# A change to a kernel

A Trainium2 kernel in raw Bass. Each change is traced through the code before it is run; then its result is given, and at the end why.

## The inputs

From the reference program:

~~~python
kernel_name = 'mk_xattn_ffn_d2_seqx_r8_659a2a'
~~~

The reference program's inputs, by name, type and shape:

~~~text
x: float32 [16, 56, 256]
ctx_2048: float32 [16, 1500, 256]
L0_xattn_Wq: float32 [256, 256]
L0_xattn_bq: float32 [256]
L0_xattn_Wkv: float32 [256, 512]
L0_xattn_bkv: float32 [512]
L0_xattn_Wp: float32 [256, 256]
L0_xattn_bp: float32 [256]
L0_ffn_gate_w: float32 [256, 32]
L0_ffn_wg: float32 [32, 256, 96]
L0_ffn_wu: float32 [32, 256, 96]
L0_ffn_wd: float32 [32, 96, 256]
L0_ffn_sg: float32 [256, 192]
L0_ffn_su: float32 [256, 192]
L0_ffn_sd: float32 [192, 256]
L1_xattn_decay: float32 []
L1_xattn_W_in: float32 [256, 256]
L1_xattn_b_in: float32 [256]
L1_xattn_W_out: float32 [256, 256]
L1_xattn_b_out: float32 [256]
L1_xattn_gamma: float32 [256]
L1_xattn_beta: float32 [256]
L1_ffn_router_w: float32 [8, 256]
L1_ffn_w1: float32 [8, 352, 256]
L1_ffn_w2: float32 [8, 256, 176]
~~~

## The kernel

This version passes the check below. Parts that the changes do not touch are left out, as marked.

~~~python
import math
from contextlib import ExitStack
import concourse.bass as bass
from concourse import mybir
BATCH, SEQ, DIM = 16, 56, 256
TOK = BATCH * SEQ
LCTX = 1500
NKEY = BATCH * LCTX
HEADS, HDIM = 16, 16
P = 128
NC = DIM // P
TT = 2 * SEQ
NTT = TOK // TT
HALF = TOK // 2
TPH = HALF // TT
KT = 125
GEN = 4
NGEN = NKEY // (KT * GEN)
GK = KT * GEN
VGEN = 2 * GEN
CT = 24
CK = CT * KT
NCH = NKEY // CK
# ... lines 24 to 27 left out
PARTS = 3
HROWS = PARTS * HDIM
QROWS = HDIM + HROWS
SROWS = 6
MROWS = SROWS + HROWS
ROWS1 = 64
QUAD = 32
# ... lines 35 to 41 left out
WGROUP = 6
BANK = 512
# ... lines 44 to 50 left out
def build(nc, t):
    f32, bf16, f16 = mybir.dt.float32, mybir.dt.bfloat16, mybir.dt.float16
    ALU, ACT, AX = mybir.AluOpType, mybir.ActivationFunctionType, mybir.AxisListType
    pe, act, dve, pool, sp = nc.tensor, nc.scalar, nc.vector, nc.gpsimd, nc.sync
    ctx = ExitStack()
    stages = [ctx]
    def semaphore(name):
        return stages[-1].enter_context(nc.semaphore(name))
# ... lines 59 to 66 left out
    def sbuf(st, name, shape, dt=f32):
        return st.enter_context(nc.sbuf_tensor(name, shape, dt))
    def psum(st, name, shape, dt=f32):
        return st.enter_context(nc.psum_tensor(name, shape, dt))
    def scratch(name, shape, dt):
        return nc.dram_tensor(name, shape, dt, kind="Internal").ap()
    dve_wrote, pool_wrote, pe_wrote = semaphore("dve_wrote"), semaphore("pool_wrote"), semaphore("pe_wrote")
    def dve_done(ins):
        ins.then_inc(dve_wrote, 1)
        dve.wait_ge(dve_wrote, 1).then_inc(dve_wrote, -1)
    def pool_done(ins):
        ins.then_inc(pool_wrote, 1)
        pool.wait_ge(pool_wrote, 1).then_inc(pool_wrote, -1)
    def pe_done(ins):
        ins.then_inc(pe_wrote, 1)
        pe.wait_ge(pe_wrote, 1).then_inc(pe_wrote, -1)
    NROWS = HEADS * QROWS
# ... lines 84 to 88 left out
    attn_sums = scratch("attn_sums", (2, 2, DIM, HALF), f32)
    attn_z = scratch("attn_z", (4, HEADS, HALF), f32)
    def token_tiles(x):
        return x.rearrange("(t p) d -> p t d", p=TT)
    def bcast(vec, n):
        return vec.rearrange("(a n) -> a n", a=1).to_broadcast([n, vec.shape[0]])
    def halves_of(w):
        return w.rearrange("(c p) n -> p c n", p=P)
    ident = sbuf(ctx, "ident", [P, P])
    ident_b = sbuf(ctx, "ident_b", [P, P], bf16)
    resid = sbuf(ctx, "resid", [TT, NTT, DIM])
    v_scale = sbuf(ctx, "v_scale", [KT, DIM])
# ... lines 101 to 106 stand in the diff
    def constants():
        ident_ready, ident_b_ready, x_landed = semaphore("ident_ready"), semaphore("ident_b_ready"), semaphore("x_landed")
        def pool_program():
            pool_done(pool.memset(ident[:, :], 0.0))
            pool.affine_select(out=ident[:, :], in_=ident[:, :], compare_op=ALU.not_equal, fill=1.0, base=0,
                               pattern=[[-1, P]], channel_multiplier=1).then_inc(ident_ready, 1)
        def dve_program():
            dve.wait_ge(ident_ready, 1).then_inc(ident_ready, -1)
            dve.tensor_copy(ident_b[:, :], ident[:, :]).then_inc(ident_b_ready, 1)
# ... lines 116 to 118 left out
        def sp_program():
            sp.dma_start(resid[:, :, :], token_tiles(t["x"])).then_inc(x_landed, 16)
# ... lines 121 to 125 left out
    class LayerNorm:
# ... lines 127 to 132 left out
        def on_dve(self):
# ... lines 134 to 139 left out
            dve.tensor_scalar(self.std[:, :], self.mv[:, :, 1], EPS, None, ALU.add).then_inc(self.var_ready, 1)
# ... lines 141 to 159 left out
    def project_tokens(hT, w, ps, width=DIM):
        for i in range(NTT):
            for c in range(NC):
                last = pe.matmul(ps[:, i, 0:width], hT[:, c, i * TT:(i + 1) * TT], w[:, c, 0:width],
                                 start=(c == 0), stop=(c == NC - 1))
        return last
# ... lines 166 to 172 stand in the diff
        rest = sbuf(st, "q_rest", [TT, NTT, DIM])
        amax = sbuf(st, "q_amax", [TT, NTT * HEADS])
        scale = sbuf(st, "q_scale_sb", [TT, NTT * HEADS])
        parts = sbuf(st, "q_parts", [TT, NTT, HEADS, QROWS], bf16)
        rows = sbuf(st, "q_rows_sb", [P, NROWS // P, TOK], bf16)
        ps = psum(st, "ps_q", [P, 4, BANK])
        psp = ps[0:TT, :, :].rearrange("p b (i n) -> p (b i) n", n=DIM)
# ... lines 180 to 187 left out
        def sp_program():
            sp.dma_start(wq[:, :, :], halves_of(t["L0_xattn_Wq"])).then_inc(wq_landed, 16)
            sp.dma_start(bq[:, :], bcast(t["L0_xattn_bq"], TT)).then_inc(bq_landed, 16)
# ... lines 191 to 194 left out
            sp.dma_start(q_rows.rearrange("(b r) n -> r b n", r=P), rows[:, :, :]).then_inc(q_stored, 16)
# ... lines 196 to 198 left out
        def pe_program():
            pe.wait_ge(h_ready, 1).then_inc(h_ready, -1)
            transpose_tokens(h, ps).then_inc(h_turned, 1)
            pe.wait_ge(wq_landed, 16).then_inc(wq_landed, -16)
            pe.wait_ge(hT_ready, 1).then_inc(hT_ready, -1)
            project_tokens(hT, wq, psp).then_inc(q_ready, 1)
# ... lines 205 to 267 left out
    NBLK = NROWS // P
    def keys_and_values():
        st = ExitStack()
# ... lines 271 to 279 left out
        rows = [sbuf(st, f"krows{u}", [P, NBLK, GK], bf16) for u in range(2)]
# ... lines 281 to 333 left out
            def project(u):
                pe.wait_ge(cx_ld[u], 16).then_inc(cx_ld[u], -16)
                for i in range(GEN):
                    pe.wait_ge(kv_bank_free, 1).then_inc(kv_bank_free, -1)
                    for c in range(NC):
                        last = pe.matmul(psk[:, i, :], cx[u][:, c, i * KT:(i + 1) * KT], wkv[:, c, :],
                                         start=(c == 0), stop=(c == NC - 1))
                    last.then_inc(kv_ready, 1)
# ... lines 342 to 408 left out
        def act_program():
            def store_rows(n, u):
# ... lines 411 to 418 left out
                act.dma_start(k_rows.rearrange("(b p) n -> p b n", p=P)[:, :, bass.ds(n * GK, GK)],
                              rows[u][:, :, :]).then_inc(rows_out[u], 16)
            def step(n, g, s, load, more, before):
                u = s % 2
                act.wait_ge(kq_ready, 1).then_inc(kq_ready, -1)
                act.activation(part(0, u), by_head(kq[u]), ACT.Copy).then_inc(high_ready, 1)
                act.wait_ge(rest_ready, 1).then_inc(rest_ready, -1)
                act.activation(part(1, u), by_head(rest[u]), ACT.Copy).then_inc(mid_ready, 1)
# ... lines 427 to 440 left out
        pool_program()
# ... lines 442 to 447 stand in the diff
    UNITS = NQB * NPIECE
    SCORES = NCH * UNITS
    EARLY = (1, 0, 1, 0, 1, 1, 0, 1, 1, 1, 1, 1)
    STEPS = NCH * CT
    MAIN = STEPS - len(EARLY)
    TURNED = len(EARLY) // 2
    SCALED, WHOLE = (5, 8), (SLOTS + 2, SLOTS + 5)
    VTILES = CT // 2
    VCOLS = CT * HDIM // 2
    def attention():
        st = ExitStack()
# ... lines 459 to 470 left out
        zeros = sbuf(st, "zeros", [KT, HALF], bf16)
        sq = sbuf(st, "sq", [QB, NQB, HEADS])
        unit_max = sbuf(st, "unit_max", [QB, NQB, NCH * NPIECE])
# ... lines 474 to 480 stand in the diff
        t_parts = sbuf(s1st, "t_parts", [KT, PARTS, HEADS, NKEY // KT], bf16)
# ... lines 482 to 492 stand in the diff
        w_out = sbuf(st, "w_out", [P, NC, DIM])
# ... lines 494 to 500 stand in the diff
        ps_t = [x[:, :].bitcast(bf16).rearrange("p (i k) -> p i k", k=P) for x in ps2]
# ... lines 502 to 508 left out
                             "q1_ld", "q1_free", "q2_ld", "q2_free", "cb_ld", "cb_free"))
# ... lines 510 to 523 stand in the diff
            def next(self):
                self.used += 1
                return ps1[self.used % self.banks]
        def pieces(step, second, more):
# ... lines 528 to 532 left out
            lo = sum(EARLY[:step - MAIN])
# ... lines 534 to 548 left out
        def sp_program():
            def load_queries(h, y):
                sp.wait_ge(q1_free[y], 1).then_inc(q1_free[y], -1)
                for i in range(PARTS):
                    lo = ROWS1 + i * HDIM
                    sp.dma_start(q1[y][lo:lo + HDIM, :], q_rows[bass.ds(h * QROWS, HDIM), :]).then_inc(q1_ld[y], 16)
# ... lines 555 to 562 left out
            def load_second(h, j, u):
                sp.wait_ge(k2_free[u], 1).then_inc(k2_free[u], -1)
                for i in range(PARTS):
                    lo = SROWS + i * HDIM
# ... lines 567 to 573 left out
            def load_pair(h, j, u):
                sp.wait_ge(k1_free[u], 1).then_inc(k1_free[u], -1)
                for i in range(PARTS):
                    lo = ROWS1 + SROWS + i * HDIM
# ... lines 578 to 592 left out
            def load_context(b, u):
                sp.wait_ge(cb_free[u], 1).then_inc(cb_free[u], -1)
                sp.dma_start(cb[u][:, :, :], ctxT[:, :, bass.ds(b * LCTX, LCTX)]).then_inc(cb_ld[u], 16)
            def load_summary_weights():
                with nc.allow_non_contiguous_dma(reason="a bias as columns, once"):
                    sp.dma_start(b_in[:, :], t["L1_xattn_b_in"].rearrange("(c p) -> p c", p=P)).then_inc(bias_landed, 16)
# ... lines 599 to 604 stand in the diff
                    sp.dma_start(attn_sums[c // 2, c % 2, bass.ds(h * HDIM, HDIM), :],
                                 av[c * QUAD:c * QUAD + HDIM, :]).then_inc(av_stored, 16)
                    sp.dma_start(attn_z[c, bass.ds(h, 1), :], av[c * QUAD + HDIM:c * QUAD + WIDE, :])\
                      .then_inc(av_stored, 16)
            def head(h1, h2, finished, y, more):
                def chunk(j, u, head_start, last):
# ... lines 611 to 620 left out
                        load_pair(h2, j, u)
                    if h1 is not None and j == 1:
# ... lines 623 to 628 stand in the diff
                        if head_start:
                            load_summary_weights()
                if h2 is not None and finished is None:
                    sp.wait_ge(t_stored, 16 * SROWS).then_inc(t_stored, -16 * SROWS)
                over_chunks(chunk)
# ... lines 634 to 641 stand in the diff
                sp.wait_ge(k1_free[u], 1).then_inc(k1_free[u], -1)
                sp.wait_ge(k2_free[u], 1).then_inc(k2_free[u], -1)
                sp.wait_ge(cb_free[u], 1).then_inc(cb_free[u], -1)
        def pe_program():
            turn = Turn()
# ... lines 647 to 654 left out
            def score(i, g, u, y):
                pe.matmul(score_bank(i, g, False)[:, 0:HALF], k2[u][:, i * KT:i * KT + P],
                          q2[y][:, g * HALF:(g + 1) * HALF], start=True, stop=True,
                          tile_position=(0, 0)).then_inc(s2_ready, 1)
# ... lines 659 to 664 left out
            def score_pair(i, u, y):
                rows = slice(ROWS1, ROWS1 + MROWS)
                pe.matmul(score_bank(i, 0, True)[:, 0:HALF], k2[u][:, i * KT:i * KT + P], q2[1 - y][:, 0:HALF],
                          start=True, stop=True, tile_position=(0, 0)).then_inc(s2_ready, 1)
                pe.matmul(score_bank(i, 1, True)[:, 0:HALF], k1[u][rows, i * KT:i * KT + P], q1[y][rows, HALF:],
                          start=True, stop=True, tile_position=(ROWS1, 0)).then_inc(pair_ready, 1)
            def piece(n, y):
                j, at, b = n // UNITS, n % UNITS // NQB, n % NQB
                u = j % 2
                ps = turn.next()
# ... lines 675 to 682 left out
            def sums(i, u, part, head_end=False):
                lo, hi = part * QUART, (part + 1) * QUART
                if part == 0:
                    pe.wait_ge(r_ready, 2).then_inc(r_ready, -2)
                    if i == 0:
                        pe.wait_ge(zt_ready, 1).then_inc(zt_ready, -1)
                for s in range(2):
                    words = r[(i + s) % SLOTS][:, :, :].bitcast(f16)
                    for g in range(2):
                        c = (2 * s + g) * QUAD
                        last = pe.matmul(psav[c:c + HDIM, lo:hi], vt[u][:, i + s, :], words[:, g, 2 * lo:2 * hi:2],
                                         start=False, stop=False, skip_group_check=True, tile_position=(0, c))
                if part == 1:
                    last.then_inc(r_free, 2)
                for s in range(2):
                    for g in range(2):
                        c = (2 * s + g) * QUAD
                        last = pe.matmul(psav[c:c + WIDE, lo:hi], zt[u][0:ONES_ROW + 1, i + s, :],
                                         e[(i + s) % SLOTS][0:ONES_ROW + 1, g, lo:hi],
                                         start=False, stop=False, skip_group_check=True, tile_position=(0, c))
                if head_end:
                    pe_done(last)
                    pe.sem_inc(e_free, 2)
                    pe.sem_inc(sums_done, 1)
                elif part == 1:
                    last.then_inc(e_free, 2)
            def sums_read():
                pe.wait_ge(av_ready, 1).then_inc(av_ready, -1)
                pe.sem_inc(av_kept, 1)
# ... lines 712 to 715 left out
            def shift_rows(places):
                pe.wait_ge(shift_ready, 1).then_inc(shift_ready, -1)
                for lo in (0, 4):
                    ps = turn.next()
                    pe.wait_ge(s1_free, 1).then_inc(s1_free, -1)
# ... lines 721 to 725 left out
            def turn_t_rows(n):
# ... lines 727 to 730 left out
                for i in range(8):
                    part, b = divmod(n * 8 + i, TB)
# ... lines 733 to 735 left out
            def sum_values(u, half):
                pe.wait_ge(vt_ready, 1).then_inc(vt_ready, -1)
                flat = vt[u][:, :, :].rearrange("p t d -> p (t d)")
                ps = turn.next()
# ... lines 740 to 745 stand in the diff
                    at = i - LAG - (1 - i % 2)
# ... lines 747 to 756 left out
                def chunk(j, u, head_start, last):
# ... lines 758 to 765 left out
                    for i in range(CT) if not first else ():
                        if i < 2 and head_start:
                            for w, g in (((CT - 2, 1),), ((CT - 1, 0), (CT - 1, 1)))[i]:
                                exponentials(w, g, 1 - u, y, True)
                        else:
# ... lines 771 to 776 stand in the diff
                    for i in range(CT) if first else ():
                        todo = pieces(j * CT + i, second, more)
# ... lines 779 to 802 left out
                if not first:
                    pe.wait_ge(s1_free, 4).then_inc(s1_free, -1)
# ... lines 805 to 807 left out
                if not second:
# ... lines 809 to 835 stand in the diff
                    act.wait_ge(sk_ld[u], 16).then_inc(sk_ld[u], -16)
# ... lines 837 to 840 left out
                for g in range(2):
                    ready = pair_ready if both and g == 1 else s2_ready
                    act.wait_ge(ready, 1).then_inc(ready, -1)
                    act.activation(e[i % SLOTS][0:KT, g, :], score_bank(i, g, both)[0:KT, 0:HALF], ACT.Exp,
                                   scale=sk[u][:, i:i + 1]).then_inc(e_wrote, 1)
            def copy_t_rows(n):
                act.wait_ge(t_turned, 1).then_inc(t_turned, -1)
                part, b = divmod(n * 8, TB)
                act.activation(t_rows_sb[:, part, b:b + 8, :], ps_t[n % 3][:, :, 0:KT], ACT.Copy).then_inc(t_wrote, 1)
# ... lines 850 to 855 left out
            def copy_sums():
                act.wait_ge(sums_done, 1).then_inc(sums_done, -1)
                act.wait_ge(av_stored, 128).then_inc(av_stored, -128)
                act.activation(av[:, :], psav[:, 0:HALF], ACT.Copy).then_inc(av_ready, 1)
# ... lines 860 to 878 left out
        def dve_program():
# ... lines 880 to 907 left out
            def shift_rows(y, pair):
                for lo, hi in ((0, BANK), (BANK, TOK)):
                    ps = turn.next()
                    dve.wait_ge(shift_turned, 1).then_inc(shift_turned, -1)
                    if pair:
                        rows = slice(ROWS1, ROWS1 + SROWS)
                        dve_done(dve.tensor_copy(q1[1 - y][rows, lo:hi], ps[rows, 0:hi - lo]))
                    copied = dve.tensor_copy(q2[y][0:SROWS, lo:hi], ps[0:SROWS, 0:hi - lo])
                    copied.then_inc(s1_free, 1) if lo == 0 else dve_done(copied)
                dve.sem_inc(s1_free, 1)
                dve.sem_inc(q2_ready, 1)
            def value_sums(u, half):
                ps = turn.next()
# ... lines 921 to 923 left out
                if half == 0:
                    copied.then_inc(s1_free, 1)
                else:
                    dve_done(copied)
                    dve.sem_inc(s1_free, 1)
                    dve.sem_inc(zt_ready, 1)
            def value_scales():
                dve.wait_ge(v_all_ready, 1).then_inc(v_all_ready, -1)
                dve_done(dve.tensor_scalar(v_scale[:, :], v_all[:, :], 1.0 / QMAX, TINY, ALU.mult, ALU.max))
                dve.reciprocal(v_inv[:, :], v_scale[:, :]).then_inc(v_inv_ready, 1)
            def weights():
# ... lines 935 to 940 left out
            def weigh_context(b, u):
                dve.wait_ge(cb_ld[u], 16).then_inc(cb_ld[u], -16)
                for c in range(NC):
                    dve_done(dve.tensor_tensor_reduce(out=prod[:, :], in0=cb[u][:, c, :], in1=keep[:, :], scale=1.0,
                                                      scalar=0.0, op0=ALU.mult, op1=ALU.add,
# ... lines 946 to 951 stand in the diff
                    summed = value_steps(j, second, more) if (last if not second else first or not last) else ()
                    if not first:
                        if head_start:
                            turn.banks = 3
                            weights()
                        weigh_context(j * 2, 0)
                        weigh_context(j * 2 + 1, 1)
# ... lines 959 to 964 stand in the diff
                            high_part()
                        if first and step == MAIN + 3:
# ... lines 967 to 984 left out
            dve.sem_inc(s1_free, 4)
# ... lines 986 to 991 stand in the diff
            dve.tensor_scalar(b_in[:, :], b_in[:, :], wsum[:, 0:1], None, ALU.mult).then_inc(b_in_ready, 1)
            dve.wait_ge(x_sum_ready, 1).then_inc(x_sum_ready, -1)
            for m in range(NC):
                last = dve.tensor_scalar(mean[:, m, :], ps1[0][:, m * BATCH:(m + 1) * BATCH], b_in[:, m:m + 1], 1.0 / LCTX,
# ... lines 996 to 1002 stand in the diff
                if i % 2 == 0:
                    pool.wait_ge(r_free, 2).then_inc(r_free, -2)
                pool.tensor_scalar(r[i % SLOTS][:, :, :], e[i % SLOTS][0:KT, :, :], 1.0, HALFWORD, ALU.mult, ALU.add)\
                    .then_inc(r_ready, 1)
            def scaled_values(h, half):
                if half == 0:
                    pool.wait_ge(vr_ld, 16).then_inc(vr_ld, -16)
                part = vr[:, half * VTILES:(half + 1) * VTILES, :]
# ... lines 1011 to 1013 left out
            def whole_values(u, half):
                if half == 0:
                    pool.wait_ge(v_free[u], 1).then_inc(v_free[u], -1)
                tiles = slice(half * VTILES, (half + 1) * VTILES)
# ... lines 1018 to 1028 left out
            def scale_parts():
                high, mid, low = (t_parts[:, i, :, :].rearrange("p h t -> p t h") for i in range(PARTS))
                pool_done(pool.tensor_copy(high, k_inv[:, :, :]))
                pool_done(pool.tensor_tensor(k_inv[:, :, :], k_inv[:, :, :], high, ALU.subtract))
                pool_done(pool.tensor_copy(mid, k_inv[:, :, :]))
                pool.tensor_tensor(low, k_inv[:, :, :], mid, ALU.subtract).then_inc(t_ready, 1)
# ... lines 1035 to 1040 stand in the diff
                pool_done(pool.memset(k2[u][:, CK:], 0.0))
                pool_done(pool.memset(k1[u][ROWS1:, CK:], 0.0))
                pool_done(pool.memset(zt[u][:, :, :], 0.0))
                pool_done(pool.memset(zt[u][:, :, HDIM:], 1.0))
                pool_done(pool.affine_select(out=zt[u][:, :, HDIM:], in_=zt[u][:, :, HDIM:], compare_op=ALU.is_ge,
                                             fill=0.0, base=KT - 1, pattern=[[0, CT]], channel_multiplier=-1))
# ... lines 1047 to 1070 left out
    class Experts:
# ... lines 1072 to 1081 left out
                semaphore(n + tag) for n in ("sel_ready", "cparts_ready", "comb_turned", "comb_ready", "gate_full",
                                             "w_full", "up_full", "gate_ready", "w_read", "hid_ready", "dn_done"))
# ... lines 1084 to 1106 left out
        def on_pe(self, hT, used=None):
# ... lines 1108 to 1114 left out
            def spread(x, n, g):
                lo = self.tiles[x][0]
# ... lines 1117 to 1132 left out
            def turn_weights():
                pe.wait_ge(self.parts_ready, 1).then_inc(self.parts_ready, -1)
                for i in range(NTT):
# ... lines 1136 to 1142 stand in the diff
                if g == 0 and x % WGROUP == 0:
                    pe.wait_ge(self.w_ld[x // WGROUP], 32).then_inc(self.w_ld[x // WGROUP], -32)
# ... lines 1145 to 1150 left out
                inner(ffn.ps_up, x, n, g, P).then_inc(self.up_full, 1)
# ... lines 1152 to 1157 stand in the diff
                before = h, x, n, g
# ... lines 1159 to 1161 left out
        def on_act(self):
            ffn = self.ffn
            for h, x, n, g in self.halves():
                act.wait_ge(self.gate_full, 1).then_inc(self.gate_full, -1)
                act.activation(ffn.gate[0:n, :], ffn.ps_gate[0:n, 0:HALF], ACT.Silu).then_inc(self.gate_ready, 1)
# ... lines 1167 to 1209 left out
    def over_tokens(v, width):
        return v[:, :].rearrange("p (o d) -> p o d", o=1).to_broadcast([TT, NTT, width])
    def per_token(v, width):
# ... lines 1213 to 1225 stand in the diff
        psp = psb[0:TT, :, :].rearrange("p b (i n) -> p (b i) n", n=DIM)
# ... lines 1227 to 1274 stand in the diff
        def act_program():
            norm.on_act()
            act.wait_ge(pad_ready, 1).then_inc(pad_ready, -1)
            act.wait_ge(gated, 1).then_inc(gated, -1)
# ... lines 1279 to 1303 stand in the diff
            dve.memset(comb[:, :, N_EXP0:], 1.0)
# ... lines 1305 to 1319 left out
    def second_block(st, h, hT, ps, psb, experts, used):
# ... lines 1321 to 1329 left out
        psp = psb[0:TT, :, :].rearrange("p b (i n) -> p (b i) n", n=DIM)
# ... lines 1331 to 1334 left out
        rw_landed, gb_landed, sel_ready, summed = (
# ... lines 1336 to 1368 left out
        def dve_program():
# ... lines 1370 to 1379 left out
            copy_transposed(hT, ps).then_inc(hT_ready, 1)
# ... lines 1381 to 1398 left out
        dve_program()
# ... lines 1400 to 1408 stand in the diff
        first, second = Experts(st, "0", N_ALL0, F0, ffn), Experts(st, "1", N_EXP1, F1, ffn)
        first_block(st, h, hT, ps, psb, first, tiles_used)
        second_block(st, h, hT, ps, psb, second, tiles_used)
# ... lines 1412 to 1414 left out
    sp.dma_start(token_tiles(t["out"]), resid[:, :, :]).then_inc(out_stored, 16)
    sp.wait_ge(out_stored, 16).then_inc(out_stored, -16)
    ctx.close()
def kernel(**inputs):
# ... lines 1419 to 1422 left out
    def tiles(w, n):
# ... lines 1424 to 1457 left out
~~~

## The check

Each version is built for the chip and then run in the instruction-level simulator with its race detector on. The run must end, and the outputs must be finite and agree with the reference within bounds. A version can fail by a data race, a semaphore race, a deadlock, NaN or inf, wrong values, a read of memory that it has not written, or a refusal by the build. The simulator fills memory that was never written with NaN and refuses most reads of bytes that still belong to an earlier tile.

## Change 1, to the kernel above

~~~diff
--- before.py
+++ after.py
@@ -101,6 +101,9 @@
     summary = sbuf(ctx, "summary", [BATCH, DIM])
     v_inv = sbuf(ctx, "v_inv", [KT, DIM])
     v_amax = sbuf(ctx, "v_amax", [KT, DIM])
+    av = sbuf(ctx, "av", [P, HALF])
+    hT = sbuf(ctx, "hT", [P, NC, TOK])
+    wp = sbuf(ctx, "wp", [P, NC, DIM])
     key_st = ExitStack()
     k_scale = sbuf(key_st, "k_scale", [KT, HEADS, NKEY // KT])
     k_inv = sbuf(key_st, "k_inv", [KT, NKEY // KT, HEADS])
@@ -166,7 +169,6 @@
     def queries():
         st = ExitStack()
         h = sbuf(st, "h", [TT, NTT, DIM])
-        hT = sbuf(st, "hT", [P, NC, TOK])
         wq = sbuf(st, "wq", [P, NC, DIM])
         bq = sbuf(st, "bq", [TT, DIM])
         q = sbuf(st, "q", [TT, NTT, DIM])
@@ -442,6 +444,9 @@
         act_program()
         st.close()
     stage(keys_and_values)
+    psA = psum(ctx, "ps_sweep1", [P, 4, BANK])
+    LAST = (HEADS - 1) % (P // HDIM) * HDIM
+    SPREAD = {(NCH - 2, 4): (0, 0), (NCH - 2, 12): (0, 1), (NCH - 1, 4): (1, 0), (NCH - 1, 12): (1, 1)}
     SLOTS = 8
     LAG = 5
     QUART = HALF // 2
@@ -474,7 +479,15 @@
         run_max = sbuf(st, "run_max", [QB, NQB])
         shift = sbuf(st, "shift", [QB, NQB])
         shift_parts = sbuf(st, "shift_parts", [QB, NQB, SROWS], bf16)
-        av = sbuf(st, "av", [P, HALF])
+        z = sbuf(st, "attn_z_sb", [HEADS - 1, 4, HALF])
+        raw = sbuf(st, "attn_raw", [P, 4, HALF])
+        attn_last = sbuf(st, "attn_last", [QUAD + HDIM, HALF])
+        wp_last = sbuf(st, "wp_last", [QUAD + HDIM, DIM])
+        bp = sbuf(st, "bp", [TT, DIM])
+        head_sel = sbuf(st, "head_sel", [HEADS, DIM])
+        one = sbuf(st, "one", [1, 1])
+        fold = sbuf(st, "fold", [P, 2, HDIM])
+        fold_z = sbuf(st, "fold_z", [P, 2, HDIM])
         decay = sbuf(st, "decay", [P, 1])
         s1st = ExitStack()
         TB = HEADS * NKEY // KT // P
@@ -482,11 +495,11 @@
         t_rows_sb = sbuf(s1st, "t_rows_sb", [P, PARTS, TB, KT], bf16)
         s1st.close()
         keep = sbuf(st, "keep", [P, LCTX])
-        ones_c = sbuf(st, "ones_c", [P, LCTX])
+        ones_c = raw[:, :, :].rearrange("p a n -> p (a n)")[:, 0:LCTX]
         weight = sbuf(st, "weight", [P, LCTX])
         wsum = sbuf(st, "wsum", [P, 1])
         cb = [sbuf(st, f"cb{u}", [P, NC, LCTX]) for u in range(2)]
-        prod = sbuf(st, "prod", [P, LCTX])
+        prod = weight
         csum = sbuf(st, "csum", [P, NC])
         ctx_sum = sbuf(st, "ctx_sum", [P, NC, BATCH])
         w_in = sbuf(st, "w_in", [P, NC, DIM])
@@ -494,7 +507,8 @@
         b_in = sbuf(st, "b_in", [P, NC])
         b_out = sbuf(st, "b_out", [BATCH, DIM])
         mean = sbuf(st, "mean_state", [P, NC, BATCH])
-        ps1 = [psum(st, f"ps_sweep1_{i}", [P, BANK]) for i in range(4)]
+        ps1 = [psA[:, i, :] for i in range(4)]
+        psp = psA[0:TT, :, :].rearrange("p b (i n) -> p (b i) n", n=DIM)
         ps2 = [psum(st, f"ps_sweep2_{i}", [P, BANK]) for i in range(3)]
         psav = psum(st, "ps_av", [P, BANK])
         last_banks = (ps2[0], ps1[3], ps2[1], ps2[2])
@@ -510,14 +524,20 @@
         e_wrote = semaphore("e_wrote")
         s2_ready, s1_ready, s1_free = (semaphore(n) for n in ("s2_ready", "s1_ready", "s1_free"))
         pair_ready = semaphore("pair_ready")
+        z_landed, raw_landed, raw_free, wp_landed, wp_last_landed, bp_landed = (
+            semaphore(n) for n in ("z_landed", "raw_landed", "raw_free", "wp_landed", "wp_last_landed", "bp_landed"))
+        z_ready, z_spread, scales_turned, wp_ready, wp_scaled, heads_ready = (
+            semaphore(n) for n in ("z_ready", "z_spread", "scales_turned", "wp_ready", "wp_scaled", "heads_ready"))
+        fold_ready, z_folded, av_folded, last_ready = (
+            semaphore(n) for n in ("fold_ready", "z_folded", "av_folded", "last_ready"))
         e_ready, e_free, r_ready, r_free = (semaphore(n) for n in ("e_ready", "e_free", "r_ready", "r_free"))
         ones_ready, decay_landed, decay_ready = (semaphore(n) for n in ("ones_ready", "decay_landed", "decay_ready"))
         shift_ready, shift_turned, q2_ready = (semaphore(n) for n in ("shift_ready", "shift_turned", "q2_ready"))
         sums_done, av_ready, av_kept, av_stored = (
             semaphore(n) for n in ("sums_done", "av_ready", "av_kept", "av_stored"))
         bias_landed, w_landed, sq_landed = semaphore("bias_landed"), semaphore("w_landed"), semaphore("sq_landed")
-        b_in_ready, x_sum_ready, mean_ready, proj_ready = (
-            semaphore(n) for n in ("b_in_ready", "x_sum_ready", "mean_ready", "proj_ready"))
+        b_in_ready, x_sum_ready, mean_ready, proj_ready, summary_ready = (
+            semaphore(n) for n in ("b_in_ready", "x_sum_ready", "mean_ready", "proj_ready", "summary_ready"))
         class Turn:
             def __init__(self):
                 self.used, self.banks = 0, 4
@@ -599,6 +619,17 @@
                 sp.dma_start(b_out[:, :], bcast(t["L1_xattn_b_out"], BATCH)).then_inc(bias_landed, 16)
                 sp.dma_start(w_in[:, :, :], halves_of(t["W_inT"])).then_inc(w_landed, 16)
                 sp.dma_start(w_out[:, :, :], halves_of(t["W_outT"])).then_inc(w_landed, 16)
+            def load_sums_half(c):
+                rows = P if c == 0 else LAST
+                for i in range(4):
+                    sp.dma_start(raw[0:rows, i, :], attn_sums[i // 2, i % 2, c * P:c * P + rows, :])\
+                      .then_inc(raw_landed, 16)
+            def load_kept_sums():
+                sp.wait_ge(av_stored, 128)
+                sp.dma_start(z[:, :, :], attn_z[:, 0:HEADS - 1, :].rearrange("g h n -> h g n")).then_inc(z_landed, 16)
+                load_sums_half(0)
+                sp.dma_start(wp[:, :, :], halves_of(t["L0_xattn_Wp"])).then_inc(wp_landed, 16)
+                sp.dma_start(bp[:, :], bcast(t["L0_xattn_bp"], TT)).then_inc(bp_landed, 16)
             def store_sums(h):
                 sp.wait_ge(av_kept, 1).then_inc(av_kept, -1)
                 for c in range(4):
@@ -623,6 +654,8 @@
                         load_scaled_queries(h1, y)
                     if finished is not None and j == 2:
                         store_sums(finished)
+                    if h1 is None and j == 4:
+                        load_kept_sums()
                     if h1 is None:
                         load_context(j * 2, 0)
                         load_context(j * 2 + 1, 1)
@@ -634,8 +667,11 @@
             sp.dma_start(decay[:, :], bcast(t["L1_xattn_decay"], P)).then_inc(decay_landed, 16)
             sp.dma_start(sq[:, :, :], q_scale.rearrange("(b p) h -> p b h", p=QB)).then_inc(sq_landed, 16)
             over_heads(head)
-            store_sums(HEADS - 1)
-            sp.wait_ge(av_stored, 128).then_inc(av_stored, -128)
+            sp.wait_ge(raw_free, 1).then_inc(raw_free, -1)
+            load_sums_half(1)
+            sp.wait_ge(wp_scaled, 1).then_inc(wp_scaled, -1)
+            for g in range(2):
+                sp.dma_start(wp_last[g * QUAD:g * QUAD + HDIM, :], wp[LAST:P, NC - 1, :]).then_inc(wp_last_landed, 16)
             for u in range(2):
                 sp.wait_ge(q1_free[u], 1).then_inc(q1_free[u], -1)
                 sp.wait_ge(q2_free[u], 1).then_inc(q2_free[u], -1)
@@ -740,6 +776,45 @@
                 pe.wait_ge(s1_free, 1).then_inc(s1_free, -1)
                 pe.matmul(ps[3 * QUAD:, 0:VCOLS], less[:, :], flat[:, half * VCOLS:(half + 1) * VCOLS],
                           start=True, stop=True, tile_position=(0, 3 * QUAD)).then_inc(vs_ready, 1)
+            def turn_scales():
+                ps = turn.next()
+                pe.wait_ge(s1_free, 1).then_inc(s1_free, -1)
+                for c in range(NC):
+                    last = pe.matmul(ps[:, c:c + 1], v_scale[0:1, c * P:(c + 1) * P], one[:, :], start=True, stop=True)
+                last.then_inc(scales_turned, 1)
+            def spread_z(c, g):
+                rows = P if c == 0 else LAST
+                ps = turn.next()
+                if (c, g) == (0, 0):
+                    pe.wait_ge(z_ready, 1).then_inc(z_ready, -1)
+                pe.wait_ge(s1_free, 1).then_inc(s1_free, -1)
+                pe.matmul(ps[0:rows, 0:HALF], head_sel[0:HEADS - 1, c * P:c * P + rows], z[:, g, :],
+                          start=True, stop=True).then_inc(z_spread, 1)
+            def project(tiles):
+                for i in tiles:
+                    if i % 2 == 0:
+                        pe.matmul(psA[0:TT, i // 2, 0:HALF], zeros[:, 0:TT], zeros[:, :], start=True, stop=True)
+                        pe.matmul(psA[0:TT, i // 2, HALF:], zeros[:, 0:TT], zeros[:, 0:BANK - HALF], start=True, stop=True)
+                    for c in range(NC):
+                        rows = P if c == 0 else LAST
+                        pe.matmul(psp[:, i, :], hT[0:rows, c, i * TT:(i + 1) * TT], wp[0:rows, c, :],
+                                  start=False, stop=False, skip_group_check=True)
+            def project_last():
+                pe.wait_ge(fold_ready, 1).then_inc(fold_ready, -1)
+                pe.wait_ge(av_ready, 1).then_inc(av_ready, -1)
+                for weights, ps, ready in ((fold_z, ps2[0], z_folded), (fold, ps2[1], av_folded)):
+                    for g in range(2):
+                        last = pe.matmul(ps[g * QUAD:g * QUAD + HDIM, 0:HALF], weights[:, g, :], av[:, :],
+                                         start=True, stop=True, tile_position=(0, g * QUAD))
+                    last.then_inc(ready, 1)
+                pe.wait_ge(wp_last_landed, 32).then_inc(wp_last_landed, -32)
+                pe.wait_ge(last_ready, 1).then_inc(last_ready, -1)
+                for i in range(NTT):
+                    rows = slice(i // TPH * QUAD, i // TPH * QUAD + HDIM)
+                    last = pe.matmul(psp[:, i, :], attn_last[rows, i % TPH * TT:(i % TPH + 1) * TT], wp_last[rows, :],
+                                     start=False, stop=False, skip_group_check=True,
+                                     tile_position=(i // TPH * QUAD, 0))
+                pe_done(last)
             def head(h1, h2, finished, y, more):
                 first, second = h1 is not None, h2 is not None
                 def step_sums(i, u, head_start):
@@ -771,6 +846,10 @@
                             for g in range(2):
                                 paired_exponentials((i - 2) % CT, g, u if i >= 2 else 1 - u, y, last and i >= 2)
                         score_pair(i, u, y)
+                        if (j, i) == (NCH - 2, 0):
+                            turn_scales()
+                        if (j, i) in SPREAD:
+                            spread_z(*SPREAD[j, i])
                         step_sums(i, u, head_start)
                         if i in summed:
                             sum_values(1 - u, summed.index(i))
@@ -809,27 +888,37 @@
                     pe.wait_ge(ones_ready, 1).then_inc(ones_ready, -1)
             pe.wait_ge(less_ready, 1).then_inc(less_ready, -1)
             over_heads(head)
-            for i in (CT - 2, CT - 1):
+            def last_exponentials(i):
                 for g in range(2):
                     paired_exponentials(i, g, 1, 0, True)
-            sums(CT - 6, 1, 1)
-            for i in (CT - 4, CT - 2):
-                for part in range(2):
-                    sums(i, 1, part, head_end=(i == CT - 2 and part == 1))
-            sums_read()
-            pe.wait_ge(s1_free, 3).then_inc(s1_free, -3)
             pe.wait_ge(w_landed, 32).then_inc(w_landed, -32)
             pe.wait_ge(b_in_ready, 1).then_inc(b_in_ready, -1)
+            pe.wait_ge(s1_free, 3).then_inc(s1_free, -3)
             for m in range(NC):
                 for c in range(NC):
                     last = pe.matmul(ps1[0][:, m * BATCH:(m + 1) * BATCH], w_in[:, c, m * P:(m + 1) * P], ctx_sum[:, c, :],
                                      start=(c == 0), stop=(c == NC - 1))
             last.then_inc(x_sum_ready, 1)
+            last_exponentials(CT - 2)
+            sums(CT - 6, 1, 1)
             pe.wait_ge(mean_ready, 1).then_inc(mean_ready, -1)
             for c in range(NC):
                 last = pe.matmul(ps1[1][0:BATCH, 0:DIM], mean[:, c, :], w_out[:, c, :],
                                  start=(c == 0), stop=(c == NC - 1))
             last.then_inc(proj_ready, 1)
+            last_exponentials(CT - 1)
+            pe.wait_ge(heads_ready, 1).then_inc(heads_ready, -1)
+            pe.wait_ge(wp_ready, 1).then_inc(wp_ready, -1)
+            sums(CT - 4, 1, 0)
+            project((4, 5))
+            sums(CT - 4, 1, 1)
+            project((6, 7))
+            pe.wait_ge(summary_ready, 1).then_inc(summary_ready, -1)
+            project((0, 1))
+            sums(CT - 2, 1, 0)
+            project((2, 3))
+            sums(CT - 2, 1, 1, head_end=True)
+            project_last()
         def act_program():
             def scores(i, u, v_used, both):
                 if i == 0:
@@ -946,6 +1035,58 @@
                                                       accum_out=csum[:, c:c + 1]))
                 dve.sem_inc(cb_free[u], 1)
                 dve_done(dve.tensor_copy(ctx_sum[:, :, bass.ds(b, 1)], csum[:, :].rearrange("p (c o) -> p c o", o=1)))
+            def invert_z():
+                dve.wait_ge(z_landed, 16).then_inc(z_landed, -16)
+                dve_done(dve.tensor_tensor(z[:, 0:2, :], z[:, 0:2, :], z[:, 2:4, :], ALU.add))
+                for i in range(4):
+                    part = z[:, i // 2, i % 2 * QUART:(i % 2 + 1) * QUART]
+                    last = dve.reciprocal(part, part)
+                last.then_inc(z_ready, 1)
+            def scale_projection():
+                ps = turn.next()
+                dve.wait_ge(wp_landed, 16).then_inc(wp_landed, -16)
+                dve.wait_ge(scales_turned, 1).then_inc(scales_turned, -1)
+                for c in range(NC):
+                    last = dve.tensor_tensor(wp[:, c, :], wp[:, c, :], ps[:, c:c + 1].to_broadcast([P, DIM]), ALU.mult)
+                dve_done(last)
+                dve.sem_inc(s1_free, 1)
+                dve.sem_inc(wp_ready, 1)
+                dve.sem_inc(wp_scaled, 1)
+            def add_steps(c):
+                rows = P if c == 0 else LAST
+                dve.wait_ge(raw_landed, 64).then_inc(raw_landed, -64)
+                dve_done(dve.tensor_tensor(raw[0:rows, 0:2, :], raw[0:rows, 0:2, :], raw[0:rows, 2:4, :], ALU.add))
+            def normalise(c, g):
+                rows = P if c == 0 else LAST
+                ps = turn.next()
+                dve.wait_ge(z_spread, 1).then_inc(z_spread, -1)
+                dve_done(dve.tensor_tensor(hT[0:rows, c, g * HALF:(g + 1) * HALF], raw[0:rows, g, :], ps[0:rows, 0:HALF],
+                                           ALU.mult))
+                dve.sem_inc(s1_free, 1)
+                if (c, g) == (0, 1):
+                    dve.sem_inc(raw_free, 1)
+            def add_bias():
+                dve.wait_ge(bp_landed, 16).then_inc(bp_landed, -16)
+                dve_done(dve.tensor_tensor(resid[:, :, :], resid[:, :, :], bp[:, :].rearrange("p (o d) -> p o d", o=1)
+                                           .to_broadcast([TT, NTT, DIM]), ALU.add))
+            def kept_sums(j, i):
+                if (j, i) == (NCH - 3, 8):
+                    invert_z()
+                if (j, i) == (NCH - 2, 0):
+                    scale_projection()
+                if j >= NCH - 2 and i == 2:
+                    add_steps(j - (NCH - 2))
+                if (j, i) in SPREAD:
+                    normalise(*SPREAD[j, i])
+                if (j, i) == (NCH - 1, CT - 1):
+                    dve.sem_inc(heads_ready, 1)
+                    add_bias()
+            def last_head():
+                dve.wait_ge(z_folded, 1).then_inc(z_folded, -1)
+                dve_done(dve.reciprocal(attn_last[:, :], ps2[0][0:QUAD + HDIM, 0:HALF]))
+                dve.wait_ge(av_folded, 1).then_inc(av_folded, -1)
+                dve.tensor_tensor(attn_last[:, :], attn_last[:, :], ps2[1][0:QUAD + HDIM, 0:HALF], ALU.mult)\
+                   .then_inc(last_ready, 1)
             def head(h1, h2, finished, y, more):
                 first, second = h1 is not None, h2 is not None
                 def chunk(j, u, head_start, last):
@@ -959,6 +1100,8 @@
                     for i in range(CT):
                         step = j * CT + i
                         todo = pieces(step, second, more) if first else []
+                        if not first:
+                            kept_sums(j, i)
                         if first and step == MAIN:
                             head_max(h1)
                         if first and step == MAIN + 1:
@@ -986,6 +1129,13 @@
             dve.sem_inc(e_free, SLOTS)
             dve.sem_inc(r_free, SLOTS)
             dve.sem_inc(av_stored, 128)
+            for g in range(2):
+                lo = g * QUAD
+                dve.tensor_tensor(fold[:, g, :], ident[:, lo:lo + HDIM], ident[:, lo + 2 * QUAD:lo + 2 * QUAD + HDIM], ALU.add)
+                lo += HDIM
+                last = dve.tensor_tensor(fold_z[:, g, :], ident[:, lo:lo + 1].to_broadcast([P, HDIM]),
+                                         ident[:, lo + 2 * QUAD:lo + 2 * QUAD + 1].to_broadcast([P, HDIM]), ALU.add)
+            last.then_inc(fold_ready, 1)
             dve.wait_ge(sq_landed, 16).then_inc(sq_landed, -16)
             over_heads(head)
             dve.wait_ge(bias_landed, 32).then_inc(bias_landed, -32)
@@ -996,7 +1146,8 @@
                                          ALU.add, ALU.mult)
             last.then_inc(mean_ready, 1)
             dve.wait_ge(proj_ready, 1).then_inc(proj_ready, -1)
-            dve_done(dve.tensor_tensor(summary[:, :], ps1[1][0:BATCH, 0:DIM], b_out[:, :], ALU.add))
+            dve.tensor_tensor(summary[:, :], ps1[1][0:BATCH, 0:DIM], b_out[:, :], ALU.add).then_inc(summary_ready, 1)
+            last_head()
         def pool_program():
             def rounded(i):
                 pool.wait_ge(e_ready, 1).then_inc(e_ready, -1)
@@ -1035,6 +1186,12 @@
             pool.memset(less[:, 0:QUAD - 3], 0.0)
             pool.memset(less[:, QUAD - 2:], 0.0)
             pool.memset(less[:, QUAD - 3:QUAD - 2], -1.0).then_inc(less_ready, 1)
+            pool_done(pool.memset(one[:, :], 1.0))
+            pool_done(pool.memset(head_sel[:, :], 1.0))
+            pool_done(pool.affine_select(out=head_sel[:, :], in_=head_sel[:, :], compare_op=ALU.is_ge, fill=0.0,
+                                         base=0, pattern=[[1, DIM]], channel_multiplier=-HDIM))
+            pool_done(pool.affine_select(out=head_sel[:, :], in_=head_sel[:, :], compare_op=ALU.is_ge, fill=0.0,
+                                         base=HDIM - 1, pattern=[[-1, DIM]], channel_multiplier=HDIM))
             scale_parts()
             pool_done(pool.memset(zeros[:, :], 0.0))
             for u in range(2):
@@ -1136,7 +1293,6 @@
                     last = pe.transpose(ffn.ps_turn[0:self.rows, i * TT:(i + 1) * TT],
                                         self.parts[:, i, :, :].rearrange("p e r -> p (e r)"), ident_b[0:TT, 0:TT])
                 last.then_inc(self.comb_turned, 1)
-                pe.wait_ge(self.sel_ready, 1).then_inc(self.sel_ready, -1)
                 pe.wait_ge(self.comb_ready, 1).then_inc(self.comb_ready, -1)
             before = None
             for h, x, n, g in self.halves():
@@ -1152,6 +1308,7 @@
                 if h > 0:
                     down(*before)
                 else:
+                    pe.wait_ge(self.sel_ready, 1).then_inc(self.sel_ready, -1)
                     clear_sums()
                     turn_weights()
                     spread(x, n, g)
@@ -1213,13 +1370,7 @@
         return v[:, :].rearrange("p (t o) -> p t o", o=1).to_broadcast([TT, NTT, width])
     def first_block(st, h, hT, ps, psb, experts, used):
         comb = experts.comb
-        attn = [sbuf(st, f"attn{i}", [P, NC, 2, HALF]) for i in range(2)]
-        z = [sbuf(st, f"attn_z{i}", [HEADS, 2, HALF]) for i in range(2)]
-        head_sel = sbuf(st, "head_sel", [HEADS, DIM])
-        one = sbuf(st, "one", [1, 1])
-        wp = sbuf(st, "wp", [P, NC, DIM])
         gw = sbuf(st, "gate_w", [P, NC, N_EXP0])
-        bp = sbuf(st, "bp", [TT, DIM])
         score = sbuf(st, "score", [TT, NTT, N_EXP0 + PAD0])
         mask = sbuf(st, "mask0", [TT, NTT, N_EXP0])
         total = sbuf(st, "total0", [TT, NTT])
@@ -1227,48 +1378,18 @@
         psr = psb[0:TT, 3, :].rearrange("p (i n) -> p i n", n=BANK // NTT)
         norm = LayerNorm(st, resid, h, "0")
         top, choose = top_mask(st, "0", N_EXP0, PAD0)
-        w_landed, bp_landed, attn_landed = semaphore("w0_landed"), semaphore("bp_landed"), semaphore("attn_landed")
-        z_ready, z_spread, aT_ready, a_proj = (semaphore(n) for n in ("z_ready", "z_spread", "aT_ready", "a_proj"))
-        one_ready, head_sel_ready, z_landed, scales_turned = (
-            semaphore(n) for n in ("one_ready", "head_sel_ready", "z_landed", "scales_turned"))
+        gw_landed = semaphore("gw_landed")
         h_ready, h_turned, hT_ready, gated = (semaphore(n) for n in ("h0_ready", "h0_turned", "hT0_ready", "gated0"))
         pad_ready, score_ready = semaphore("pad_ready"), semaphore("score_ready")
         def sp_program():
-            for i in range(2):
-                sp.dma_start(z[i][:, :, :], attn_z[2 * i:2 * i + 2, :, :].rearrange("g h n -> h g n"))\
-                  .then_inc(z_landed, 16)
-            for i in range(2):
-                for g in range(2):
-                    sp.dma_start(attn[i][:, :, g, :], attn_sums[i, g].rearrange("(c p) n -> p c n", p=P))\
-                      .then_inc(attn_landed, 16)
-            sp.dma_start(wp[:, :, :], halves_of(t["L0_xattn_Wp"])).then_inc(w_landed, 16)
-            sp.dma_start(gw[:, :, :], halves_of(t["L0_ffn_gate_w"])).then_inc(w_landed, 16)
-            sp.dma_start(bp[:, :], bcast(t["L0_xattn_bp"], TT)).then_inc(bp_landed, 16)
+            sp.dma_start(gw[:, :, :], halves_of(t["L0_ffn_gate_w"])).then_inc(gw_landed, 16)
             experts.on_sp(t["gu0"], t["dn0"])
         def pool_program():
-            pool.memset(one[:, :], 1.0).then_inc(one_ready, 1)
-            pool_done(pool.memset(head_sel[:, :], 1.0))
-            pool_done(pool.affine_select(out=head_sel[:, :], in_=head_sel[:, :], compare_op=ALU.is_ge, fill=0.0,
-                                         base=0, pattern=[[1, DIM]], channel_multiplier=-HDIM))
-            pool.affine_select(out=head_sel[:, :], in_=head_sel[:, :], compare_op=ALU.is_ge, fill=0.0, base=HDIM - 1,
-                               pattern=[[-1, DIM]], channel_multiplier=HDIM).then_inc(head_sel_ready, 1)
             experts.on_pool()
         def pe_program():
-            pe.wait_ge(one_ready, 1).then_inc(one_ready, -1)
-            for c in range(NC):
-                last = pe.matmul(psb[:, 0, c:c + 1], v_scale[0:1, c * P:(c + 1) * P], one[:, :], start=True, stop=True)
-            last.then_inc(scales_turned, 1)
-            pe.wait_ge(head_sel_ready, 1).then_inc(head_sel_ready, -1)
-            pe.wait_ge(z_ready, 1).then_inc(z_ready, -1)
-            for c in range(NC):
-                for g in range(2):
-                    last = pe.matmul(ps[:, 2 * c + g, 0:HALF], head_sel[:, c * P:(c + 1) * P], z[0][:, g, :],
-                                     start=True, stop=True)
-            last.then_inc(z_spread, 1)
-            pe.wait_ge(aT_ready, 1).then_inc(aT_ready, -1)
-            project_tokens(hT, wp, psp).then_inc(a_proj, 1)
             pe.wait_ge(h_ready, 1).then_inc(h_ready, -1)
             transpose_tokens(h, ps).then_inc(h_turned, 1)
+            pe.wait_ge(gw_landed, 16).then_inc(gw_landed, -16)
             pe.wait_ge(hT_ready, 1).then_inc(hT_ready, -1)
             project_tokens(hT, gw, psr, N_EXP0).then_inc(gated, 1)
             experts.on_pe(hT, used)
@@ -1279,25 +1400,7 @@
             act.activation(score[:, :, PAD0:], psr[:, :, 0:N_EXP0], ACT.Sigmoid).then_inc(score_ready, 1)
             experts.on_act()
         def dve_program():
-            dve.wait_ge(bp_landed, 16).then_inc(bp_landed, -16)
-            dve.wait_ge(z_landed, 32).then_inc(z_landed, -32)
-            dve_done(dve.tensor_tensor(z[0][:, :, :], z[0][:, :, :], z[1][:, :, :], ALU.add))
-            dve.reciprocal(z[0][:, :, :], z[0][:, :, :]).then_inc(z_ready, 1)
-            dve.wait_ge(w_landed, 32).then_inc(w_landed, -32)
-            dve.wait_ge(scales_turned, 1).then_inc(scales_turned, -1)
-            for c in range(NC):
-                last = dve.tensor_tensor(wp[:, c, :], wp[:, c, :], psb[:, 0, c:c + 1].to_broadcast([P, DIM]), ALU.mult)
-            dve_done(last)
-            dve.wait_ge(attn_landed, 64).then_inc(attn_landed, -64)
-            dve_done(dve.tensor_tensor(attn[0][:, :, :, :], attn[0][:, :, :, :], attn[1][:, :, :, :], ALU.add))
-            dve.wait_ge(z_spread, 1).then_inc(z_spread, -1)
-            for c in range(NC):
-                last = dve.tensor_tensor(hT[:, c, :].rearrange("p (g n) -> p g n", g=2), attn[0][:, c, :, :],
-                                         ps[:, 2 * c:2 * c + 2, 0:HALF], ALU.mult)
-            last.then_inc(aT_ready, 1)
-            dve.wait_ge(a_proj, 1).then_inc(a_proj, -1)
             dve_done(dve.tensor_tensor(resid[:, :, :], resid[:, :, :], psp, ALU.add))
-            dve_done(dve.tensor_tensor(resid[:, :, :], resid[:, :, :], over_tokens(bp, DIM), ALU.add))
             norm.on_dve().then_inc(h_ready, 1)
             dve.wait_ge(h_turned, 1).then_inc(h_turned, -1)
             copy_transposed(hT, ps).then_inc(hT_ready, 1)
@@ -1400,9 +1503,7 @@
     def epilogue():
         st = ExitStack()
         h = sbuf(st, "h0", [TT, NTT, DIM])
-        hT = sbuf(st, "hT0", [P, NC, TOK])
-        ps = psum(st, "ps_a", [P, 4, BANK])
-        psb = psum(st, "ps_b", [P, 4, BANK])
+        ps, psb = psum(st, "ps_a", [P, 4, BANK]), psA
         ffn = HiddenLayers(st, ps, psb)
         tiles_used = semaphore("tiles_used")
         pool_done(pool.memset(ffn.zeros[:, :], 0.0))
~~~

### Trace

1. Hunks in order.
 - `av`, `hT`, `wp` move to `ctx`. `queries` drops its own `hT`.
 - `psA` (4 banks) goes on `ctx`; `LAST` and `SPREAD` are added.
 - Attention gains `z`, `raw`, `attn_last`, `wp_last`, `bp`, `head_sel`, `one`, `fold`, `fold_z`. `ones_c` becomes a view of `raw`, and `prod` becomes `weight`. `ps1` becomes slices of `psA`.
 - New semaphores are added.
 - SP: `load_kept_sums` at j == 4 of the last head, `load_sums_half(1)` and the `wp_last` copies after the heads; `store_sums(HEADS - 1)` goes.
 - PE: `turn_scales`, `spread_z`, `project`, `project_last`, and a reordered tail.
 - DVE: `kept_sums`, `last_head`, the folds. Pool: `one`, `head_sel`.
 - Epilogue: the attention prologue is removed, `psb` is `psA`, and `sel_ready` is waited on earlier.

2. Constants. NCH = 24000/3000 = 8, HALF = 448, TPH = 4 and LAST = 15 % 8 * 16 = 112. SPREAD is therefore (6,4), (6,12), (7,4), (7,12). PSUM is psA 4 + ps2 3 + psav 1 = 8 banks in attention, and ps_a 4 + psA 4 = 8 in the epilogue. `psA` is allocated after `stage(keys_and_values)` and outlives both.

3. SBUF. Attention adds about 19.5 KB of new tensors plus hT and wp, and drops two tensors of 6000 bytes. The full total cannot be formed. Do the shifted tensors meet live bytes? `t_parts` and `t_rows_sb` take 18432 + 18000 = 36432 bytes. After them in the same space come keep, weight, wsum and cb, about 36004 bytes, so csum, ctx_sum and the start of `w_in` now overlap the tail of `t_rows_sb`. `w_in` is loaded by `load_summary_weights` in the last head; SP waited on `t_stored` in the second `head` call. ctx_sum is written only after `cb_ld`, which comes from SP later than that wait.

4. Does the DMA into `raw` overwrite `ones_c` in use? `weights()` runs on DVE before `weigh_context(0, 0)`. SP at j == 1 waits on `cb_free[0]`, which that call increments after its `dve_done`. SP at j == 4 is later on the same queue. `prod` over `weight` is written after `weights()`; the multiplier is `keep`. The body of `weights` is left out.

5. `sp.wait_ge(av_stored, 128)` has no decrement. `store_sums(14)` at j == 2 follows `av_kept`, which follows ACT's decrement to 0 for head 14, so only that head's eight stores (8 × 16) reach 128. Could ACT's decrement for head 15 come first? `copy_sums` needs `sums_done`, PE reaches that after `heads_ready`, DVE after `raw_landed`, and SP issued those loads after the wait. That chain orders it. Earlier heads' stores were awaited by ACT before each copy. Head 15 takes the last 128 down to 0, with no final store.

6. `raw` twice. The first half needs 4 × 16 = 64, taken at (6,2). `raw_free` comes after `normalise(0, 1)` at (6,12), and the second half is issued only then; DVE takes 64 at (7,2). Before it, SP must finish the chunk-7 loads, which need `cb_free` from chunk 6 and key slots from chunk 5. No cycle forms.

7. Turn order. PE takes a bank at (6,0) and at the SPREAD steps before `sum_values` of the same step. DVE calls `kept_sums(j, i)` at the top of the step; the call of `value_sums` is left out, but the only printed place above `kept_sums` computes `summed`, not the copy. Each wait on `s1_free` is matched by one increment, so `pe.wait_ge(s1_free, 3)` still finds three.

8. `one` and `head_sel` are written after the `less_ready` increment. Does PE see them? Pool completes them with `pool_done`, then later issues `rounded`, whose `r_ready` PE waits on in every pair of sums long before (6,0). `z` is inverted at (5,8) and signalled by `z_ready`; the four reciprocals finish in order, because the Trainium skill calls VectorE strict FIFO.

9. Tail order. In the loop, i = 23 runs at = 18 part 0. The tail runs (18,1), (20,0), (20,1), (22,0), (22,1), the same sequence as before. x_sum now stands before `last_exponentials` and needs `b_in_ready`. DVE reaches that after (7,23), and its printed waits on `z_spread`, `raw_landed` and `bp_landed` up to there need nothing from PE's tail. `r_ready` for tiles 22 and 23 follows `last_exponentials(CT - 1)`, which precedes `sums(CT - 2, 1, 0)`.

10. Banks in `project`. (4,5) writes bank 2, free by the three tokens. (6,7) writes bank 3, which is `ps1[3]` in `last_banks`, read by ACT. Its last reader, tile 22's exponentials, comes before it; the `e_wrote` wait inside `paired_exponentials` is left out. (0,1) writes bank 0 and (2,3) bank 1, both after `summary_ready`, by which DVE has read both.

11. Accumulation. Does the second zero matmul, `start=True` on columns 448 to 511, undo the first? The Trainium skill (PSUM) says it clears the bits of the whole bank, not the data. The c = 0 matmul then overwrites columns 0 to 447 and adds to zero in the rest; c = 1 adds. The result is right either way. `project_last` adds on set bits.

12. Row tiles in `project_last`: i = 0..3 use row tile 0 and banks 0, 1; i = 4..7 use row tile 32 and banks 2, 3. The skill's warning concerns different row tiles in one bank, and these never share one.

13. Values. Stored index c is 2s + g. `raw[0:2] + raw[2:4]` and the same on `z` add over s. `fold` picks rows 32g and 32g + 64; `fold_z` picks 32g + 16 and its partner. `attn_last` rows 32g match token half g = i // TPH. `wp_last` copies wp rows 112..127 of c = 1 after `wp_scaled`, so it is scaled as well. `project` omits those rows.

14. NaN in `av`? `copy_sums` reads all 128 partitions of psav, so these were already required to be written; the zero weights then multiply finite values. `reciprocal` over `ps2[0][0:48]` also covers rows 16..31, which the fold does not write: they hold finite old scores of the same tensor. An exact zero there would give inf; those `attn_last` rows are never used by a matmul, but the multiply in `last_head` still reads them.

15. Epilogue. The removed `one_ready` and `head_sel_ready` waits had ordered `ffn.zeros` (pool) before PE. The earlier `sel_ready` wait stands before `clear_sums()`. Would it cycle with `comb_turned`? Its producer is left out; the `sel` rows look like pool constants. `gw_landed` now guards the gate matmul directly. DVE reads `psp` before `h_ready`, and PE writes psb bank 3 only after `hT_ready`.

16. No failure follows from the printed lines. The riskiest new access is `project((6, 7))` on `ps1[3]`, closed by `last_exponentials(CT - 2)` ahead of it. The remaining doubts are SBUF space and the unseen producer of `sel_ready`. A pass is forecast.

Verdict before the run: it passes the check (chance of passing: 79 in 100).

### Result

The version passed the check.

## Why change 1 passed

A near version failed with a data race:

~~~text
RaceCondition: Single-core race (core 0)
READ(ffn_zeros) without proper synchronization with prior op WRITE(ffn_zeros) which is Pool instruction #3770, but this READ is only synchronized with Pool instructions through #3769.
Prior Instruction I-93502 :  PL Memset out=[dt.bfloat16@ffn_zeros_set:[[512, 128], [1, 512]]] mode=Const constant=0  update:S[pool_wrote]++1
Current Instruction I-93560 :  PE Matmult out=[dt.float32@ps_a_set:[[2048, 112], [1, 512]]] in=[dt.bfloat16@ffn_zeros_set:[[512, 128], [1, 512]], dt.bfloat16@ffn_zeros_set:[[512, 128], [1, 112]]] start_tensor_calc=True stop_tensor_calc=True tile_size=(128, 128) tile_position=(0, 0) 
~~~

From that version to this one:

~~~diff
--- before.py
+++ after.py
@@ -1294,5 +1294,4 @@
                                         self.parts[:, i, :, :].rearrange("p e r -> p (e r)"), ident_b[0:TT, 0:TT])
                 last.then_inc(self.comb_turned, 1)
-                pe.wait_ge(self.sel_ready, 1).then_inc(self.sel_ready, -1)
                 pe.wait_ge(self.comb_ready, 1).then_inc(self.comb_ready, -1)
             before = None
@@ -1310,4 +1309,5 @@
                     down(*before)
                 else:
+                    pe.wait_ge(self.sel_ready, 1).then_inc(self.sel_ready, -1)
                     clear_sums()
                     turn_weights()
~~~

The change could most easily have broken at the first PE read of `ffn.zeros`. Pool writes that buffer with `pool_done(pool.memset(ffn.zeros[:, :], 0.0))` in `epilogue`. `pool_done` makes only Pool wait, so it tells PE nothing.

In the kernel before the change, PE's waits on `one_ready` and `head_sel_ready` in `first_block` met Pool increments issued after that memset. They ordered it for PE by accident. The change deletes both waits along with the attention prologue.

The near version kept the `sel_ready` wait inside `turn_weights`, after `clear_sums()`. Its message names the result: a PE matmul reads `ffn_zeros` while synchronized with Pool only through #3769, and the memset is #3770. The matmul is likely the first one of `clear_sums()`, whose body is not printed.

In this version `pe.wait_ge(self.sel_ready, 1)` stands directly before `clear_sums()`. The wait covers the memset if a Pool instruction after #3770 makes the increment, likely in `experts.on_pool()`. That producer is left out, but the pass fits it.

The deciding rule is that, with no barrier between, another engine's write is ordered only by a wait on an increment that follows its completion. The message applies this rule, and the Trainium skill says the engines run in parallel and synchronize only through semaphores.

On a chip. No chip run of this version is shown, and a pass in the simulator leaves that open.

The trace in hindsight. The forecast was right. Step 15 decided it: it saw that the removed `one_ready` and `head_sel_ready` waits had ordered `ffn.zeros`, and that the moved wait stands before `clear_sums()`. 

Step 15's "look like pool constants" is a guess about the left-out producer of `sel_ready`. Steps 4, 7 and 10 also lean on left-out lines (the body of `weights`, the call of `value_sums`, the body of `paired_exponentials`). Step 16 names `project((6, 7))` as the riskiest access, while the near version broke at `ffn.zeros`.

The pass settles, for the check, the SBUF space left open in step 3 and the `sel_ready` producer. It also fits an ordering the trace did not examine: DVE's epilogue read of `psp` after `project_last`, for which no PE-to-DVE wait is printed.

To carry over. When a change deletes a prologue with its semaphore waits, list which other writes by the same producer engine those waits also ordered, and check that a remaining wait precedes the first consumer read. A same-engine wait such as `pool_done` does not order another engine.
